# A change to a kernel

A Trainium2 kernel in raw Bass. Each change is traced through the code before it is run; then its result is given, and at the end why.

## The inputs

From the reference program:

~~~python
kernel_name = 'mk_cond_seq_d1_seqx_r4_f1df57'
_drawn_inputs = setup_inputs
def setup_inputs(seed: int=0):
    np.random.seed(seed)
    _w = jnp.asarray
    def _rec_inputs():
        import jax
        import jax.numpy as jnp
        _rk = jax.random.key(seed)
        x = -1.528e-05 + 0.9999 * jax.random.normal(jax.random.fold_in(_rk, 1), (32, 64, 512), jnp.float32)
        _lenS = 64 - jax.random.randint(jax.random.fold_in(_rk, 7), (32,), 0, max(1, 64 // 4) + 1, jnp.int32)
        _lenS2 = 64 - jax.random.randint(jax.random.fold_in(_rk, 8), (32,), 0, max(1, 64 // 4) + 1, jnp.int32)
        itok_B_1_2 = jax.random.randint(jax.random.fold_in(_rk, 11), (32,), 1, 3, jnp.int32)
        return (x, itok_B_1_2)
    x, itok_B_1_2 = _rec_inputs()
    def _L0_cond_setup():
        import jax, jax.numpy as jnp
        import numpy as np
        H = 512
        K = 256
        R = 3
        B = 8
        S = 512
        LN_EPS = 1e-05
        key = jax.random.key(seed)
        ks = jax.random.split(key, 8)
        sd_d = 1.0 / np.sqrt(H)
        sd_u = 1.0 / np.sqrt(K)
        return {'role': jax.random.randint(ks[0], (B,), 0, R), 'hidden_states': jax.random.normal(ks[1], (B, S, H), dtype=jnp.float32), 'W_down': jax.random.uniform(ks[2], (R, H, K), jnp.float32, -sd_d, sd_d), 'b_down': jax.random.uniform(ks[3], (R, K), jnp.float32, -sd_d, sd_d), 'W_up': jax.random.uniform(ks[4], (R, K, H), jnp.float32, -sd_u, sd_u), 'b_up': jax.random.uniform(ks[5], (R, H), jnp.float32, -sd_u, sd_u), 'gamma': jnp.ones((R, H), jnp.float32), 'beta': jnp.zeros((R, H), jnp.float32)}
    _L0_cond_all = _L0_cond_setup()
    _L0_cond_in = {k: v for k, v in _L0_cond_all.items() if k in ('W_down', 'b_down', 'W_up', 'b_up', 'gamma', 'beta')}
    del _L0_cond_all
    return {'x': x, 'itok_B_1_2': itok_B_1_2, 'L0_cond_W_down': _L0_cond_in['W_down'], 'L0_cond_b_down': _L0_cond_in['b_down'], 'L0_cond_W_up': _L0_cond_in['W_up'], 'L0_cond_b_up': _L0_cond_in['b_up'], 'L0_cond_gamma': _L0_cond_in['gamma'], 'L0_cond_beta': _L0_cond_in['beta']}
def setup_inputs(seed=0):
    import zlib
    import numpy as np
    out = dict(_drawn_inputs(seed))
    spreads = {'L0_cond_gamma': (1.0, 0.2), 'L0_cond_beta': (0.0, 0.1)}
    factors = {'L0_cond_b_down': 6.659}
    for name, (base, spread) in spreads.items():
        noise = np.random.default_rng([zlib.crc32(name.encode()), seed]).standard_normal(out[name].shape)
        drawn = base * np.exp(spread * noise) if base else spread * noise
        out[name] = jnp.asarray(drawn.astype(out[name].dtype))
    for name, factor in factors.items():
        out[name] = (out[name] * factor).astype(out[name].dtype)
    return out
~~~

## The kernel

This version passes the check below.

~~~python
from contextlib import ExitStack
import concourse.bass as bass
from concourse import mybir
FP32 = mybir.dt.float32
FP32R = mybir.dt.float32r
INT32 = mybir.dt.int32
ALU = mybir.AluOpType
ACT = mybir.ActivationFunctionType
AX = mybir.AxisListType
def adapter_kernel(nc, x, role, w_down, b_down, w_up, b_up, gamma, beta, out):
    B, S, H = x.shape
    R, _, K = w_down.shape
    P = 128
    HC = H // P
    KC = K // P
    DUMMIES = out.shape[0] - B
    N = B + DUMMIES
    T = N * S // P
    PER_TILE = P // S
    EPS = 1e-5
    RING = 4
    FIRST, LAST = 3, T - 3
    ROUNDS = (LAST - FIRST + 1) // RING
    assert PER_TILE == 2 and DUMMIES == 2 and R == 3 and ROUNDS * RING == LAST - FIRST + 1
    with ExitStack() as ctx:
        def sb(name, shape, dt=FP32):
            return ctx.enter_context(nc.sbuf_tensor(name, shape, dt))
        def ps(name, shape, dt=FP32):
            return ctx.enter_context(nc.psum_tensor(name, shape, dt))
        def sem(name):
            return ctx.enter_context(nc.semaphore(name))
        role_raw = sb("role_raw", [N, B], INT32)
        role_f = sb("role_f", [N, N])
        role_of_row = sb("role_of_row", [N, R, N])
        member = sb("member", [N, R, N])
        ones_row = sb("ones_row", [N, R * N])
        seq_no = sb("seq_no", [N, R, N])
        place_no = sb("place_no", [N, 1])
        count = sb("count", [N, R])
        count_i = sb("count_i", [N, R], INT32)
        odd_i = sb("odd_i", [N, R], INT32)
        odd = sb("odd", [N, R])
        rank = sb("rank", [N, R * N])
        hit = sb("hit", [N, R * N])
        hit_no = sb("hit_no", [N, R * N])
        order_col = sb("order_col", [N, 1])
        first_place = sb("first_place", [1, T])
        past_role0 = sb("past_role0", [1, T])
        store_at = sb("store_at", [1, N], INT32)
        load_at = sb("load_at", [1, N], INT32)
        tile_role = sb("tile_role", [1, T], INT32)
        ident = sb("ident", [P, P])
        wd_raw = sb("wd_raw", [P, R, HC * K])
        wu_raw = sb("wu_raw", [P, R, KC * H])
        wd_hi = sb("wd_hi", [P, R * HC * K], FP32R)
        wd_lo = sb("wd_lo", [P, R * HC * K], FP32R)
        wu_hi = sb("wu_hi", [P, R * KC * H], FP32R)
        wu_lo = sb("wu_lo", [P, R * KC * H], FP32R)
        bd_rows = sb("bd_rows", [R * KC, P])
        bd_cols = sb("bd_cols", [P, R * KC])
        bu_rep = sb("bu_rep", [P, R * H])
        gamma_rep = sb("gamma_rep", [P, R * H])
        beta_rep = sb("beta_rep", [P, R * H])
        minus_half = sb("minus_half", [P, 1])
        x_sb = [sb(f"x_sb{i}", [P, H]) for i in range(RING)]
        xb = [sb(f"xb{i}", [P, H]) for i in range(RING)]
        o_sb = [sb(f"o_sb{i}", [P, H]) for i in range(RING)]
        xh = [sb(f"xh{i}", [P, H], FP32R) for i in range(2)]
        xl = [sb(f"xl{i}", [P, H], FP32R) for i in range(2)]
        h_sb = [sb(f"h_sb{i}", [P, K]) for i in range(2)]
        g = [sb(f"g{i}", [P, K]) for i in range(2)]
        gh = [sb(f"gh{i}", [P, K], FP32R) for i in range(2)]
        gl = [sb(f"gl{i}", [P, K], FP32R) for i in range(2)]
        y_sb = [sb(f"y_sb{i}", [P, H]) for i in range(2)]
        ysum = [sb(f"ysum{i}", [P, 1]) for i in range(2)]
        neg_mean = [sb(f"neg_mean{i}", [P, 1]) for i in range(2)]
        sq = sb("sq", [P, H])
        sqsum = [sb(f"sqsum{i}", [P, 1]) for i in range(2)]
        var_eps = [sb(f"var_eps{i}", [P, 1]) for i in range(2)]
        rstd = [sb(f"rstd{i}", [P, 1]) for i in range(2)]
        scaled = [sb(f"scaled{i}", [P, H]) for i in range(2)]
        xT_ps = [ps(f"xT_ps{i}", [P, H]) for i in range(2)]
        h_ps = [ps(f"h_ps{i}", [P, 512]) for i in range(2)]
        hT_ps = [ps(f"hT_ps{i}", [P, 512]) for i in range(2)]
        u_ps = [ps(f"u_ps{i}", [P, H]) for i in range(2)]
        role_loaded = sem("role_loaded")
        consts_ready = sem("consts_ready")
        ident_zeroed = sem("ident_zeroed")
        ident_ready = sem("ident_ready")
        sort_step = sem("sort_step")
        order_row = sem("order_row")
        order_ready = sem("order_ready")
        wd_loaded = [sem(f"wd_loaded{r}") for r in range(R)]
        wu_loaded = [sem(f"wu_loaded{r}") for r in range(R)]
        bd_loaded = sem("bd_loaded")
        bd_turned = sem("bd_turned")
        bd_ready = sem("bd_ready")
        bu_loaded = sem("bu_loaded")
        gamma_loaded = sem("gamma_loaded")
        beta_loaded = sem("beta_loaded")
        wd_hi_ready = sem("wd_hi_ready")
        wd_lo_ready = sem("wd_lo_ready")
        wu_hi_ready = sem("wu_hi_ready")
        wu_lo_ready = sem("wu_lo_ready")
        x_loaded = [sem(f"x_loaded{i}") for i in range(RING)]
        xT_ready = sem("xT_ready")
        xh_ready = sem("xh_ready")
        xl_ready = sem("xl_ready")
        xb_ready = sem("xb_ready")
        h_ready = sem("h_ready")
        h_copied = sem("h_copied")
        hT_ready = sem("hT_ready")
        g_ready = sem("g_ready")
        gh_ready = sem("gh_ready")
        gl_ready = sem("gl_ready")
        u_ready = sem("u_ready")
        y_ready = sem("y_ready")
        mean_ready = sem("mean_ready")
        sq_ready = sem("sq_ready")
        var_ready = sem("var_ready")
        waits_passed = sem("waits_passed")
        rstd_ready = sem("rstd_ready")
        scaled_ready = sem("scaled_ready")
        o_ready = sem("o_ready")
        stored = [sem(f"stored{i}") for i in range(RING)]
        block = ctx.enter_context(nc.Block())
        def all_steps(eng, step):
            for s in range(-2, FIRST):
                step(s, s, lambda t: 0 <= t < T)
            with eng.Fori(0, ROUNDS) as i:
                for j in range(RING):
                    step(i * RING + FIRST + j, FIRST + j, lambda t: True)
            for s in range(LAST + 1, T + 3):
                step(s, s, lambda t: 0 <= t < T)
        @block.sync
        def _(sp):
            sp.dma_start(role_raw[:, :], role.partition_broadcast(N)).then_inc(role_loaded, 16)
            sp.dma_start(bd_rows[:, :], b_down.rearrange("r (c p) -> (r c) p", p=P)).then_inc(bd_loaded, 16)
            sp.wait_ge(order_ready, 2)
            def load(t, n):
                slot = n % RING
                if n >= RING:
                    sp.wait_ge(xT_ready, t - (RING - 1))
                    sp.wait_ge(xb_ready, t - (RING - 1))
                for half in range(PER_TILE):
                    at = sp.value_load(load_at[0:1, bass.ds(t * PER_TILE + half, 1)], min_val=0, max_val=B - 1)
                    sp.dma_start(x_sb[slot][half * S:(half + 1) * S, :],
                                 x[bass.ds(at, 1), :, :].rearrange("b s h -> (b s) h")).then_inc(x_loaded[slot], 16)
            def store(t, n):
                slot = n % RING
                sp.wait_ge(o_ready, t + 1)
                for half in range(PER_TILE):
                    at = sp.value_load(store_at[0:1, bass.ds(t * PER_TILE + half, 1)], min_val=0, max_val=N - 1)
                    sp.dma_start(out[bass.ds(at, 1), :, :].rearrange("b s h -> (b s) h"),
                                 o_sb[slot][half * S:(half + 1) * S, :]).then_inc(stored[slot], 16)
            AHEAD = 4
            for t in range(AHEAD):
                load(t, t)
            for s in range(AHEAD, 8):
                load(s, s)
            with sp.Fori(0, 2) as i:
                for j in range(RING):
                    load(i * RING + 8 + j, 8 + j)
                    store(i * RING + j, j)
            load(16, 16)
            for t in range(8, T):
                store(t, t)
            for slot in range(RING):
                sp.wait_ge(stored[slot], 32 * len(range(slot, T, RING)))
        @block.gpsimd
        def _(pool):
            pool.memset(ident[:, :], 0.0).then_inc(ident_zeroed, 1)
            pool.iota(role_of_row[:, :, :], [[1, R], [0, N]], base=0, channel_multiplier=0,
                      allow_small_or_imprecise_dtypes=True).then_inc(consts_ready, 1)
            pool.iota(seq_no[:, :, :], [[0, R], [1, N]], base=0, channel_multiplier=0,
                      allow_small_or_imprecise_dtypes=True).then_inc(consts_ready, 1)
            pool.iota(place_no[:, :], [[0, 1]], base=1, channel_multiplier=1,
                      allow_small_or_imprecise_dtypes=True).then_inc(consts_ready, 1)
            pool.iota(first_place[:, :], [[PER_TILE, T]], base=0, channel_multiplier=0,
                      allow_small_or_imprecise_dtypes=True).then_inc(consts_ready, 1)
            pool.wait_ge(ident_zeroed, 1)
            pool.affine_select(out=ident[:, :], in_=ident[:, :], compare_op=ALU.not_equal, fill=1.0,
                               base=0, pattern=[[-1, P]], channel_multiplier=1).then_inc(ident_ready, 1)
            pool.memset(minus_half[:, :], -0.5).then_inc(consts_ready, 1)
            pool.dma_start(bu_rep[:, :], b_up.rearrange("r h -> (r h)").partition_broadcast(P)).then_inc(bu_loaded, 16)
            pool.dma_start(gamma_rep[:, :], gamma.rearrange("r h -> (r h)").partition_broadcast(P)).then_inc(gamma_loaded, 16)
            pool.dma_start(beta_rep[:, :], beta.rearrange("r h -> (r h)").partition_broadcast(P)).then_inc(beta_loaded, 16)
            pool.wait_ge(consts_ready, 5)
            pool.wait_ge(order_ready, 3)
            pool.wait_ge(bu_loaded, 16)
            def step(s, n, has):
                if has(n + 2):
                    slot = (n + 2) % RING
                    r = pool.value_load(tile_role[0:1, bass.ds(s + 2, 1)], min_val=0, max_val=R - 1)
                    pool.wait_ge(x_loaded[slot], ((s + 2 - slot) * 8 + 32) if isinstance(s, int) else (s + 2 - slot) * 8 + 32)
                    if n + 2 >= RING:
                        pool.wait_ge(y_ready, s + 2 - (RING - 1))
                    pool.tensor_tensor(xb[slot][:, :], x_sb[slot][:, :], bu_rep[:, bass.ds(r * H, H)],
                                       ALU.add).then_inc(xb_ready, 1)
                if has(n - 2):
                    b = n % 2
                    pool.wait_ge(sq_ready, s - 1)
                    if n - 2 >= 2:
                        pool.wait_ge(o_ready, s - 3)
                    pool.sem_inc(waits_passed, 1)
                    pool.tensor_scalar(var_eps[b][:, :], sqsum[b][:, :], 1.0 / H, EPS, ALU.mult, ALU.add).then_inc(var_ready, 1)
                    pool.wait_ge(var_ready, s - 1)
                    pool.tensor_tensor(rstd[b][:, :], var_eps[b][:, :], minus_half[:, :], ALU.pow).then_inc(rstd_ready, 1)
                if has(n):
                    b = n % 2
                    pool.wait_ge(g_ready, s + 1)
                    if n >= 2:
                        pool.wait_ge(u_ready, s - 1)
                    pool.sem_inc(waits_passed, 1)
                    pool.tensor_copy(gh[b][:, :], g[b][:, :]).then_inc(gh_ready, 1)
                    pool.wait_ge(gh_ready, s + 1)
                    pool.tensor_tensor(gl[b][:, :], g[b][:, :], gh[b][:, :].bitcast(FP32), ALU.subtract).then_inc(gl_ready, 1)
            all_steps(pool, step)
        @block.scalar
        def _(act):
            for r in range(R):
                act.dma_start(wd_raw[:, r, :].rearrange("p (c k) -> p c k", k=K),
                              w_down[r, :, :].rearrange("(c p) k -> p c k", p=P)).then_inc(wd_loaded[r], 16)
            for r in range(R):
                act.dma_start(wu_raw[:, r, :].rearrange("p (c h) -> p c h", h=H),
                              w_up[r, :, :].rearrange("(c p) h -> p c h", p=P)).then_inc(wu_loaded[r], 16)
            for r in range(R):
                act.wait_ge(wd_loaded[r], 16)
                act.activation(wd_hi[:, r * HC * K:(r + 1) * HC * K], wd_raw[:, r, :], ACT.Copy).then_inc(wd_hi_ready, 1)
            act.wait_ge(bd_turned, 1)
            act.activation(bd_cols[:, :], hT_ps[1][:, 0:R * KC], ACT.Copy).then_inc(bd_ready, 1)
            act.wait_ge(bd_ready, 1)
            act.wait_ge(order_ready, 3)
            def step(s, n, has):
                if has(n + 2):
                    b = n % 2
                    act.wait_ge(xT_ready, s + 3)
                    if n + 2 >= 2:
                        act.wait_ge(h_ready, s + 1)
                    act.activation(xh[b][:, :], xT_ps[b][:, :], ACT.Copy).then_inc(xh_ready, 1)
                if n in (-2, -1, 0):
                    r = n + 2
                    act.wait_ge(wu_loaded[r], 16)
                    act.activation(wu_hi[:, r * KC * H:(r + 1) * KC * H], wu_raw[:, r, :], ACT.Copy).then_inc(wu_hi_ready, 1)
                if has(n - 2):
                    b = n % 2
                    act.wait_ge(mean_ready, s - 1)
                    if n - 2 >= 1:
                        act.wait_ge(sq_ready, s - 2)
                    if n - 2 >= 2:
                        act.wait_ge(var_ready, s - 3)
                    act.activation(sq[:, :], y_sb[b][:, :], ACT.Square, bias=neg_mean[b][:, :],
                                   accum_out=sqsum[b][:, :]).then_inc(sq_ready, 1)
                if has(n + 1):
                    b = (n + 1) % 2
                    act.wait_ge(h_ready, s + 2)
                    if n + 1 >= 2:
                        act.wait_ge(hT_ready, s)
                    act.activation(h_sb[b][:, :], h_ps[b][:, 0:K], ACT.Copy).then_inc(h_copied, 1)
                if has(n):
                    b = n % 2
                    r = act.value_load(tile_role[0:1, bass.ds(s, 1)], min_val=0, max_val=R - 1)
                    act.wait_ge(hT_ready, s + 1)
                    if n >= 2:
                        act.wait_ge(gl_ready, s - 1)
                    for c in range(KC):
                        ins = act.activation(g[b][:, c * P:(c + 1) * P], hT_ps[b][:, c * P:(c + 1) * P], ACT.Gelu,
                                             bias=bd_cols[:, bass.ds(r * KC + c, 1)])
                    ins.then_inc(g_ready, 1)
            all_steps(act, step)
        @block.vector
        def _(dve):
            dve.memset(ones_row[:, :], 1.0).then_inc(sort_step, 1)
            dve.wait_ge(role_loaded, 16)
            dve.tensor_scalar(role_f[:, 0:B], role_raw[:, :], 0.0, R - 1.0, ALU.max, ALU.min).then_inc(sort_step, 1)
            dve.wait_ge(sort_step, 2)
            dve.wait_ge(consts_ready, 4)
            dve.tensor_tensor(member[:, :, 0:B], role_f[:, 0:B].unsqueeze(1).broadcast_to([N, R, B]),
                              role_of_row[:, :, 0:B], ALU.is_equal).then_inc(sort_step, 1)
            dve.wait_ge(sort_step, 3)
            dve.reduce_sum(count[:, :], member[:, :, 0:B], axis=AX.X).then_inc(sort_step, 1)
            dve.wait_ge(sort_step, 4)
            dve.tensor_copy(count_i[:, :], count[:, :]).then_inc(sort_step, 1)
            dve.wait_ge(sort_step, 5)
            dve.tensor_scalar(odd_i[:, :], count_i[:, :], 1, None, ALU.bitwise_and).then_inc(sort_step, 1)
            dve.wait_ge(sort_step, 6)
            dve.tensor_copy(odd[:, :], odd_i[:, :]).then_inc(sort_step, 1)
            dve.wait_ge(sort_step, 7)
            dve.tensor_tensor(role_f[:, B:B + 1], odd[:, 0:1], odd[:, 1:2], ALU.is_lt).then_inc(sort_step, 1)
            dve.scalar_tensor_tensor(role_f[:, B + 1:B + 2], odd[:, 2:3], 2.0, odd[:, 1:2], ALU.mult, ALU.max).then_inc(sort_step, 1)
            dve.wait_ge(sort_step, 9)
            dve.tensor_tensor(member[:, :, B:N], role_f[:, B:N].unsqueeze(1).broadcast_to([N, R, DUMMIES]),
                              role_of_row[:, :, B:N], ALU.is_equal).then_inc(sort_step, 1)
            dve.wait_ge(sort_step, 10)
            flat = member[:, :, :].rearrange("p r n -> p (r n)")
            dve.tensor_tensor_scan(rank[:, :], ones_row[:, :], flat, 0.0, ALU.mult, ALU.add).then_inc(sort_step, 1)
            dve.wait_ge(sort_step, 11)
            dve.scalar_tensor_tensor(hit[:, :], rank[:, :], place_no[:, 0:1], flat, ALU.is_equal, ALU.mult).then_inc(sort_step, 1)
            dve.wait_ge(sort_step, 12)
            dve.scalar_tensor_tensor(hit_no[:, :], hit[:, :], 1.0, seq_no[:, :, :].rearrange("p r n -> p (r n)"),
                                     ALU.mult, ALU.mult, accum_out=order_col[:, :]).then_inc(sort_step, 1)
            dve.tensor_scalar(past_role0[:, :], first_place[:, :], rank[0:1, N - 1:N], None, ALU.is_ge).then_inc(sort_step, 1)
            dve.wait_ge(sort_step, 14)
            dve.scalar_tensor_tensor(tile_role[:, :], first_place[:, :], rank[0:1, 2 * N - 1:2 * N], past_role0[:, :],
                                     ALU.is_ge, ALU.add)
            dve.wait_ge(order_row, 1)
            dve.tensor_scalar(load_at[:, :], hT_ps[0][0:1, 0:N], B - 1.0, None, ALU.min).then_inc(order_ready, 1)
            dve.tensor_copy(store_at[:, :], hT_ps[0][0:1, 0:N]).then_inc(order_ready, 2)
            for r in range(R):
                dve.wait_ge(wd_hi_ready, r + 1)
                cols = slice(r * HC * K, (r + 1) * HC * K)
                dve.tensor_tensor(wd_lo[:, cols], wd_raw[:, r, :], wd_hi[:, cols].bitcast(FP32), ALU.subtract).then_inc(wd_lo_ready, 1)
            dve.wait_ge(gamma_loaded, 16)
            dve.wait_ge(beta_loaded, 16)
            def step(s, n, has):
                if has(n + 2):
                    b = n % 2
                    dve.wait_ge(xh_ready, s + 3)
                    dve.tensor_tensor(xl[b][:, :], xT_ps[b][:, :], xh[b][:, :].bitcast(FP32), ALU.subtract).then_inc(xl_ready, 1)
                if n in (-2, -1, 0):
                    r = n + 2
                    dve.wait_ge(wu_hi_ready, r + 1)
                    cols = slice(r * KC * H, (r + 1) * KC * H)
                    dve.tensor_tensor(wu_lo[:, cols], wu_raw[:, r, :], wu_hi[:, cols].bitcast(FP32), ALU.subtract).then_inc(wu_lo_ready, 1)
                if has(n - 2):
                    b, slot = n % 2, (n - 2) % RING
                    dve.wait_ge(u_ready, s - 1)
                    dve.wait_ge(xb_ready, s - 1)
                    if n - 2 >= 2:
                        dve.wait_ge(sq_ready, s - 3)
                        dve.wait_ge(scaled_ready, s - 3)
                    dve.scalar_tensor_tensor(y_sb[b][:, :], u_ps[b][:, :], 1.0, xb[slot][:, :], ALU.mult, ALU.add,
                                             accum_out=ysum[b][:, :]).then_inc(y_ready, 1)
                if has(n - 3):
                    b = (n - 3) % 2
                    r = dve.value_load(tile_role[0:1, bass.ds(s - 3, 1)], min_val=0, max_val=R - 1)
                    if n - 3 >= 2:
                        dve.wait_ge(o_ready, s - 4)
                    dve.wait_ge(mean_ready, s - 2)
                    dve.scalar_tensor_tensor(scaled[b][:, :], y_sb[b][:, :], neg_mean[b][:, :],
                                             gamma_rep[:, bass.ds(r * H, H)], ALU.add, ALU.mult).then_inc(scaled_ready, 1)
                if has(n - 2):
                    b = n % 2
                    dve.wait_ge(y_ready, s - 1)
                    dve.tensor_scalar(neg_mean[b][:, :], ysum[b][:, :], -1.0 / H, None, ALU.mult).then_inc(mean_ready, 1)
                if has(n - 3):
                    b, slot = (n - 3) % 2, (n - 3) % RING
                    dve.wait_ge(rstd_ready, s - 2)
                    dve.wait_ge(scaled_ready, s - 2)
                    if n - 3 >= RING:
                        dve.wait_ge(stored[slot], (s - 3 - slot) * 8)
                    dve.scalar_tensor_tensor(o_sb[slot][:, :], scaled[b][:, :], rstd[b][:, :],
                                             beta_rep[:, bass.ds(r * H, H)], ALU.mult, ALU.add).then_inc(o_ready, 1)
            all_steps(dve, step)
        @block.tensor
        def _(pe):
            pe.wait_ge(ident_ready, 1)
            pe.wait_ge(bd_loaded, 16)
            pe.transpose(hT_ps[1][:, 0:R * KC], bd_rows[:, :], ident[0:R * KC, 0:R * KC]).then_inc(bd_turned, 1)
            pe.wait_ge(sort_step, 13)
            pe.matmul(hT_ps[0][0:1, 0:N], order_col[:, :], ident[0:N, 0:N], start=True, stop=True).then_inc(order_row, 1)
            pe.wait_ge(order_ready, 3)
            pe.wait_ge(bd_ready, 1)
            def step(s, n, has):
                if has(n + 2):
                    b, slot = n % 2, (n + 2) % RING
                    pe.wait_ge(x_loaded[slot], (s + 2 - slot) * 8 + 32)
                    if n + 2 >= 2:
                        pe.wait_ge(xl_ready, s + 1)
                    for c in range(HC):
                        ins = pe.transpose(xT_ps[b][:, c * P:(c + 1) * P], x_sb[slot][:, c * P:(c + 1) * P], ident[:, :])
                    ins.then_inc(xT_ready, 1)
                if has(n + 1):
                    b = (n + 1) % 2
                    r = pe.value_load(tile_role[0:1, bass.ds(s + 1, 1)], min_val=0, max_val=R - 1)
                    if n + 1 == 0:
                        pe.wait_ge(wd_lo_ready, R)
                    pe.wait_ge(xl_ready, s + 2)
                    if n + 1 >= 2:
                        pe.wait_ge(h_copied, s)
                    for c in range(HC):
                        cols = slice(c * P, (c + 1) * P)
                        w = bass.ds(r * (HC * K) + c * K, K)
                        pe.matmul(h_ps[b][:, 0:K], xh[b][:, cols], wd_hi[:, w], start=(c == 0), stop=False)
                        pe.matmul(h_ps[b][:, 0:K], xh[b][:, cols], wd_lo[:, w], start=False, stop=False)
                        ins = pe.matmul(h_ps[b][:, 0:K], xl[b][:, cols], wd_hi[:, w], start=False, stop=(c == HC - 1))
                    ins.then_inc(h_ready, 1)
                if has(n):
                    b = n % 2
                    pe.wait_ge(h_copied, s + 1)
                    if n >= 2:
                        pe.wait_ge(g_ready, s - 1)
                    for c in range(KC):
                        ins = pe.transpose(hT_ps[b][:, c * P:(c + 1) * P], h_sb[b][:, c * P:(c + 1) * P], ident[:, :])
                    ins.then_inc(hT_ready, 1)
                if has(n - 1):
                    b = (n - 1) % 2
                    r = pe.value_load(tile_role[0:1, bass.ds(s - 1, 1)], min_val=0, max_val=R - 1)
                    if n - 1 == 0:
                        pe.wait_ge(wu_lo_ready, R)
                    pe.wait_ge(gl_ready, s)
                    if n - 1 >= 2:
                        pe.wait_ge(y_ready, s - 2)
                    for c in range(KC):
                        cols = slice(c * P, (c + 1) * P)
                        w = bass.ds(r * (KC * H) + c * H, H)
                        pe.matmul(u_ps[b][:, :], gh[b][:, cols], wu_hi[:, w], start=(c == 0), stop=False)
                        pe.matmul(u_ps[b][:, :], gh[b][:, cols], wu_lo[:, w], start=False, stop=False)
                        ins = pe.matmul(u_ps[b][:, :], gl[b][:, cols], wu_hi[:, w], start=False, stop=(c == KC - 1))
                    ins.then_inc(u_ready, 1)
            all_steps(pe, step)
_INS = ["x", "itok_B_1_2", "L0_cond_W_down", "L0_cond_b_down", "L0_cond_W_up", "L0_cond_b_up",
        "L0_cond_gamma", "L0_cond_beta"]
def kernel(**inputs):
    import numpy as _np
    import concourse.bacc as _bacc
    from concourse import mybir as _mybir
    from concourse.bass_utils import run_bass_kernel_spmd as _run
    nc = _bacc.Bacc("TRN2", target_bir_lowering=False, num_devices=1)
    arrays, args = {}, []
    for name in _INS:
        a = _np.ascontiguousarray(inputs[name])
        arrays[f"in_{name}"] = a
        args.append(nc.dram_tensor(f"in_{name}", a.shape, _mybir.dt.from_np(a.dtype), kind="ExternalInput").ap())
    b, s, h = inputs["x"].shape
    args.append(nc.dram_tensor("out_y", (b + 2, s, h), _mybir.dt.float32, kind="ExternalOutput").ap())
    adapter_kernel(nc, *args)
    r = _run(nc, [arrays], core_ids=[0])
    return r.results[0]["out_y"][:b]
~~~

## The check

Each version is built for the chip and then run in the instruction-level simulator with its race detector on. The run must end, and the outputs must be finite and agree with the reference within bounds. A version can fail by a data race, a semaphore race, a deadlock, NaN or inf, wrong values, a read of memory that it has not written, or a refusal by the build. The simulator fills memory that was never written with NaN and refuses most reads of bytes that still belong to an earlier tile.

## Change 1, to the kernel above

~~~diff
--- before.py
+++ after.py
@@ -36,18 +36,17 @@
         ones_row = sb("ones_row", [N, R * N])
         seq_no = sb("seq_no", [N, R, N])
         place_no = sb("place_no", [N, 1])
-        count = sb("count", [N, R])
         count_i = sb("count_i", [N, R], INT32)
-        odd_i = sb("odd_i", [N, R], INT32)
-        odd = sb("odd", [N, R])
+        odd = sb("odd", [N, R], INT32)
         rank = sb("rank", [N, R * N])
-        hit = sb("hit", [N, R * N])
+        member_no = sb("member_no", [N, R * N])
         hit_no = sb("hit_no", [N, R * N])
         order_col = sb("order_col", [N, 1])
         first_place = sb("first_place", [1, T])
         past_role0 = sb("past_role0", [1, T])
+        load_pair = sb("load_pair", [1, N])
+        load_at = sb("load_at", [1, T], INT32)
         store_at = sb("store_at", [1, N], INT32)
-        load_at = sb("load_at", [1, N], INT32)
         tile_role = sb("tile_role", [1, T], INT32)
         ident = sb("ident", [P, P])
         wd_raw = sb("wd_raw", [P, R, HC * K])
@@ -64,7 +63,7 @@
         minus_half = sb("minus_half", [P, 1])
         x_sb = [sb(f"x_sb{i}", [P, H]) for i in range(RING)]
         xb = [sb(f"xb{i}", [P, H]) for i in range(RING)]
-        o_sb = [sb(f"o_sb{i}", [P, H]) for i in range(RING)]
+        o_sb = sb("o_sb", [P, T * H])
         xh = [sb(f"xh{i}", [P, H], FP32R) for i in range(2)]
         xl = [sb(f"xl{i}", [P, H], FP32R) for i in range(2)]
         h_sb = [sb(f"h_sb{i}", [P, K]) for i in range(2)]
@@ -122,7 +121,7 @@
         rstd_ready = sem("rstd_ready")
         scaled_ready = sem("scaled_ready")
         o_ready = sem("o_ready")
-        stored = [sem(f"stored{i}") for i in range(RING)]
+        stored = sem("stored")
         block = ctx.enter_context(nc.Block())
         def all_steps(eng, step):
             for s in range(-2, FIRST):
@@ -132,41 +131,52 @@
                     step(i * RING + FIRST + j, FIRST + j, lambda t: True)
             for s in range(LAST + 1, T + 3):
                 step(s, s, lambda t: 0 <= t < T)
+        def from_table(eng, table, at, most):
+            return nc.values_load(table[0:1, bass.ds(at, 1)], engines=[eng.engine], min_val=0, max_val=most,
+                                  skip_runtime_bounds_check_because="the sorting makes it so")
         @block.sync
         def _(sp):
             sp.dma_start(role_raw[:, :], role.partition_broadcast(N)).then_inc(role_loaded, 16)
+            for r in range(R):
+                sp.dma_start(wd_raw[:, r, :].rearrange("p (c k) -> p c k", k=K),
+                             w_down[r, :, :].rearrange("(c p) k -> p c k", p=P)).then_inc(wd_loaded[r], 16)
             sp.dma_start(bd_rows[:, :], b_down.rearrange("r (c p) -> (r c) p", p=P)).then_inc(bd_loaded, 16)
-            sp.wait_ge(order_ready, 2)
+            sp.wait_ge(order_ready, 1)
             def load(t, n):
                 slot = n % RING
+                pair = from_table(sp, load_at, t, B * B - 1)
                 if n >= RING:
                     sp.wait_ge(xT_ready, t - (RING - 1))
                     sp.wait_ge(xb_ready, t - (RING - 1))
-                for half in range(PER_TILE):
-                    at = sp.value_load(load_at[0:1, bass.ds(t * PER_TILE + half, 1)], min_val=0, max_val=B - 1)
+                for half, at in enumerate((pair // B, pair % B)):
                     sp.dma_start(x_sb[slot][half * S:(half + 1) * S, :],
                                  x[bass.ds(at, 1), :, :].rearrange("b s h -> (b s) h")).then_inc(x_loaded[slot], 16)
             def store(t, n):
-                slot = n % RING
+                at = from_table(sp, store_at, t * PER_TILE, N - 1)
                 sp.wait_ge(o_ready, t + 1)
-                for half in range(PER_TILE):
-                    at = sp.value_load(store_at[0:1, bass.ds(t * PER_TILE + half, 1)], min_val=0, max_val=N - 1)
-                    sp.dma_start(out[bass.ds(at, 1), :, :].rearrange("b s h -> (b s) h"),
-                                 o_sb[slot][half * S:(half + 1) * S, :]).then_inc(stored[slot], 16)
-            AHEAD = 4
-            for t in range(AHEAD):
+                sp.dma_start(out[bass.ds(at, 1), :, :].rearrange("b s h -> (b s) h"),
+                             o_sb[0:S, bass.ds(t * H, H)]).then_inc(stored, 16)
+            load(0, 0)
+            load(1, 1)
+            for r in range(R):
+                sp.dma_start(wu_raw[:, r, :].rearrange("p (c h) -> p c h", h=H),
+                             w_up[r, :, :].rearrange("(c p) h -> p c h", p=P)).then_inc(wu_loaded[r], 16)
+            load(2, 2)
+            sp.dma_start(bu_rep[:, :], b_up.rearrange("r h -> (r h)").partition_broadcast(P)).then_inc(bu_loaded, 16)
+            load(3, 3)
+            sp.dma_start(gamma_rep[:, :], gamma.rearrange("r h -> (r h)").partition_broadcast(P)).then_inc(gamma_loaded, 16)
+            load(4, 4)
+            sp.dma_start(beta_rep[:, :], beta.rearrange("r h -> (r h)").partition_broadcast(P)).then_inc(beta_loaded, 16)
+            for t in range(5, 2 * RING):
                 load(t, t)
-            for s in range(AHEAD, 8):
-                load(s, s)
-            with sp.Fori(0, 2) as i:
+            with sp.Fori(0, (T - 1) // RING - 2) as i:
                 for j in range(RING):
-                    load(i * RING + 8 + j, 8 + j)
+                    load((i + 2) * RING + j, 2 * RING + j)
                     store(i * RING + j, j)
-            load(16, 16)
-            for t in range(8, T):
+            load(T - 1, T - 1)
+            for t in range(T - 1 - 2 * RING, T):
                 store(t, t)
-            for slot in range(RING):
-                sp.wait_ge(stored[slot], 32 * len(range(slot, T, RING)))
+            sp.wait_ge(stored, 16 * N)
         @block.gpsimd
         def _(pool):
             pool.memset(ident[:, :], 0.0).then_inc(ident_zeroed, 1)
@@ -182,16 +192,13 @@
             pool.affine_select(out=ident[:, :], in_=ident[:, :], compare_op=ALU.not_equal, fill=1.0,
                                base=0, pattern=[[-1, P]], channel_multiplier=1).then_inc(ident_ready, 1)
             pool.memset(minus_half[:, :], -0.5).then_inc(consts_ready, 1)
-            pool.dma_start(bu_rep[:, :], b_up.rearrange("r h -> (r h)").partition_broadcast(P)).then_inc(bu_loaded, 16)
-            pool.dma_start(gamma_rep[:, :], gamma.rearrange("r h -> (r h)").partition_broadcast(P)).then_inc(gamma_loaded, 16)
-            pool.dma_start(beta_rep[:, :], beta.rearrange("r h -> (r h)").partition_broadcast(P)).then_inc(beta_loaded, 16)
             pool.wait_ge(consts_ready, 5)
             pool.wait_ge(order_ready, 3)
             pool.wait_ge(bu_loaded, 16)
             def step(s, n, has):
                 if has(n + 2):
                     slot = (n + 2) % RING
-                    r = pool.value_load(tile_role[0:1, bass.ds(s + 2, 1)], min_val=0, max_val=R - 1)
+                    r = from_table(pool, tile_role, s + 2, R - 1)
                     pool.wait_ge(x_loaded[slot], ((s + 2 - slot) * 8 + 32) if isinstance(s, int) else (s + 2 - slot) * 8 + 32)
                     if n + 2 >= RING:
                         pool.wait_ge(y_ready, s + 2 - (RING - 1))
@@ -200,30 +207,17 @@
                 if has(n - 2):
                     b = n % 2
                     pool.wait_ge(sq_ready, s - 1)
-                    if n - 2 >= 2:
-                        pool.wait_ge(o_ready, s - 3)
                     pool.sem_inc(waits_passed, 1)
                     pool.tensor_scalar(var_eps[b][:, :], sqsum[b][:, :], 1.0 / H, EPS, ALU.mult, ALU.add).then_inc(var_ready, 1)
                     pool.wait_ge(var_ready, s - 1)
                     pool.tensor_tensor(rstd[b][:, :], var_eps[b][:, :], minus_half[:, :], ALU.pow).then_inc(rstd_ready, 1)
                 if has(n):
                     b = n % 2
-                    pool.wait_ge(g_ready, s + 1)
-                    if n >= 2:
-                        pool.wait_ge(u_ready, s - 1)
-                    pool.sem_inc(waits_passed, 1)
-                    pool.tensor_copy(gh[b][:, :], g[b][:, :]).then_inc(gh_ready, 1)
                     pool.wait_ge(gh_ready, s + 1)
                     pool.tensor_tensor(gl[b][:, :], g[b][:, :], gh[b][:, :].bitcast(FP32), ALU.subtract).then_inc(gl_ready, 1)
             all_steps(pool, step)
         @block.scalar
         def _(act):
-            for r in range(R):
-                act.dma_start(wd_raw[:, r, :].rearrange("p (c k) -> p c k", k=K),
-                              w_down[r, :, :].rearrange("(c p) k -> p c k", p=P)).then_inc(wd_loaded[r], 16)
-            for r in range(R):
-                act.dma_start(wu_raw[:, r, :].rearrange("p (c h) -> p c h", h=H),
-                              w_up[r, :, :].rearrange("(c p) h -> p c h", p=P)).then_inc(wu_loaded[r], 16)
             for r in range(R):
                 act.wait_ge(wd_loaded[r], 16)
                 act.activation(wd_hi[:, r * HC * K:(r + 1) * HC * K], wd_raw[:, r, :], ACT.Copy).then_inc(wd_hi_ready, 1)
@@ -232,6 +226,10 @@
             act.wait_ge(bd_ready, 1)
             act.wait_ge(order_ready, 3)
             def step(s, n, has):
+                if has(n):
+                    r = from_table(act, tile_role, s, R - 1)
+                if has(n - 3):
+                    store_to = from_table(act, store_at, (s - 3) * PER_TILE + 1, N - 1)
                 if has(n + 2):
                     b = n % 2
                     act.wait_ge(xT_ready, s + 3)
@@ -239,16 +237,14 @@
                         act.wait_ge(h_ready, s + 1)
                     act.activation(xh[b][:, :], xT_ps[b][:, :], ACT.Copy).then_inc(xh_ready, 1)
                 if n in (-2, -1, 0):
-                    r = n + 2
-                    act.wait_ge(wu_loaded[r], 16)
-                    act.activation(wu_hi[:, r * KC * H:(r + 1) * KC * H], wu_raw[:, r, :], ACT.Copy).then_inc(wu_hi_ready, 1)
+                    rr = n + 2
+                    act.wait_ge(wu_loaded[rr], 16)
+                    act.activation(wu_hi[:, rr * KC * H:(rr + 1) * KC * H], wu_raw[:, rr, :], ACT.Copy).then_inc(wu_hi_ready, 1)
                 if has(n - 2):
                     b = n % 2
                     act.wait_ge(mean_ready, s - 1)
                     if n - 2 >= 1:
                         act.wait_ge(sq_ready, s - 2)
-                    if n - 2 >= 2:
-                        act.wait_ge(var_ready, s - 3)
                     act.activation(sq[:, :], y_sb[b][:, :], ACT.Square, bias=neg_mean[b][:, :],
                                    accum_out=sqsum[b][:, :]).then_inc(sq_ready, 1)
                 if has(n + 1):
@@ -259,7 +255,6 @@
                     act.activation(h_sb[b][:, :], h_ps[b][:, 0:K], ACT.Copy).then_inc(h_copied, 1)
                 if has(n):
                     b = n % 2
-                    r = act.value_load(tile_role[0:1, bass.ds(s, 1)], min_val=0, max_val=R - 1)
                     act.wait_ge(hT_ready, s + 1)
                     if n >= 2:
                         act.wait_ge(gl_ready, s - 1)
@@ -267,6 +262,15 @@
                         ins = act.activation(g[b][:, c * P:(c + 1) * P], hT_ps[b][:, c * P:(c + 1) * P], ACT.Gelu,
                                              bias=bd_cols[:, bass.ds(r * KC + c, 1)])
                     ins.then_inc(g_ready, 1)
+                if has(n - 3):
+                    act.wait_ge(o_ready, s - 2)
+                    act.dma_start(out[bass.ds(store_to, 1), :, :].rearrange("b s h -> (b s) h"),
+                                  o_sb[S:P, bass.ds((s - 3) * H, H)]).then_inc(stored, 16)
+                if has(n):
+                    act.wait_ge(g_ready, s + 1)
+                    if n >= 2:
+                        act.wait_ge(u_ready, s - 1)
+                    act.activation(gh[b][:, :], g[b][:, :], ACT.Copy).then_inc(gh_ready, 1)
             all_steps(act, step)
         @block.vector
         def _(dve):
@@ -278,41 +282,64 @@
             dve.tensor_tensor(member[:, :, 0:B], role_f[:, 0:B].unsqueeze(1).broadcast_to([N, R, B]),
                               role_of_row[:, :, 0:B], ALU.is_equal).then_inc(sort_step, 1)
             dve.wait_ge(sort_step, 3)
-            dve.reduce_sum(count[:, :], member[:, :, 0:B], axis=AX.X).then_inc(sort_step, 1)
+            with nc.allow_low_precision(reason="counts up to B are exact"):
+                dve.reduce_sum(count_i[:, :], member[:, :, 0:B], axis=AX.X).then_inc(sort_step, 1)
             dve.wait_ge(sort_step, 4)
-            dve.tensor_copy(count_i[:, :], count[:, :]).then_inc(sort_step, 1)
+            dve.tensor_scalar(odd[:, :], count_i[:, :], 1, None, ALU.bitwise_and).then_inc(sort_step, 1)
             dve.wait_ge(sort_step, 5)
-            dve.tensor_scalar(odd_i[:, :], count_i[:, :], 1, None, ALU.bitwise_and).then_inc(sort_step, 1)
-            dve.wait_ge(sort_step, 6)
-            dve.tensor_copy(odd[:, :], odd_i[:, :]).then_inc(sort_step, 1)
-            dve.wait_ge(sort_step, 7)
             dve.tensor_tensor(role_f[:, B:B + 1], odd[:, 0:1], odd[:, 1:2], ALU.is_lt).then_inc(sort_step, 1)
             dve.scalar_tensor_tensor(role_f[:, B + 1:B + 2], odd[:, 2:3], 2.0, odd[:, 1:2], ALU.mult, ALU.max).then_inc(sort_step, 1)
-            dve.wait_ge(sort_step, 9)
+            dve.wait_ge(sort_step, 7)
             dve.tensor_tensor(member[:, :, B:N], role_f[:, B:N].unsqueeze(1).broadcast_to([N, R, DUMMIES]),
                               role_of_row[:, :, B:N], ALU.is_equal).then_inc(sort_step, 1)
-            dve.wait_ge(sort_step, 10)
+            dve.wait_ge(sort_step, 8)
             flat = member[:, :, :].rearrange("p r n -> p (r n)")
             dve.tensor_tensor_scan(rank[:, :], ones_row[:, :], flat, 0.0, ALU.mult, ALU.add).then_inc(sort_step, 1)
-            dve.wait_ge(sort_step, 11)
-            dve.scalar_tensor_tensor(hit[:, :], rank[:, :], place_no[:, 0:1], flat, ALU.is_equal, ALU.mult).then_inc(sort_step, 1)
-            dve.wait_ge(sort_step, 12)
-            dve.scalar_tensor_tensor(hit_no[:, :], hit[:, :], 1.0, seq_no[:, :, :].rearrange("p r n -> p (r n)"),
-                                     ALU.mult, ALU.mult, accum_out=order_col[:, :]).then_inc(sort_step, 1)
+            dve.tensor_tensor(member_no[:, :], flat, seq_no[:, :, :].rearrange("p r n -> p (r n)"), ALU.mult).then_inc(sort_step, 1)
+            dve.wait_ge(sort_step, 10)
+            dve.scalar_tensor_tensor(hit_no[:, :], rank[:, :], place_no[:, 0:1], member_no[:, :],
+                                     ALU.is_equal, ALU.mult, accum_out=order_col[:, :]).then_inc(sort_step, 1)
             dve.tensor_scalar(past_role0[:, :], first_place[:, :], rank[0:1, N - 1:N], None, ALU.is_ge).then_inc(sort_step, 1)
-            dve.wait_ge(sort_step, 14)
+            dve.wait_ge(order_row, 1)
+            dve.tensor_scalar(load_pair[:, :], hT_ps[0][0:1, 0:N], B - 1.0, None, ALU.min).then_inc(sort_step, 1)
+            dve.wait_ge(sort_step, 13)
+            dve.scalar_tensor_tensor(load_at[:, :], load_pair[:, 0:N:2], float(B), load_pair[:, 1:N:2],
+                                     ALU.mult, ALU.add).then_inc(order_ready, 1)
+            dve.tensor_copy(store_at[:, :], hT_ps[0][0:1, 0:N]).then_inc(order_ready, 1)
             dve.scalar_tensor_tensor(tile_role[:, :], first_place[:, :], rank[0:1, 2 * N - 1:2 * N], past_role0[:, :],
-                                     ALU.is_ge, ALU.add)
-            dve.wait_ge(order_row, 1)
-            dve.tensor_scalar(load_at[:, :], hT_ps[0][0:1, 0:N], B - 1.0, None, ALU.min).then_inc(order_ready, 1)
-            dve.tensor_copy(store_at[:, :], hT_ps[0][0:1, 0:N]).then_inc(order_ready, 2)
+                                     ALU.is_ge, ALU.add).then_inc(order_ready, 1)
             for r in range(R):
                 dve.wait_ge(wd_hi_ready, r + 1)
                 cols = slice(r * HC * K, (r + 1) * HC * K)
                 dve.tensor_tensor(wd_lo[:, cols], wd_raw[:, r, :], wd_hi[:, cols].bitcast(FP32), ALU.subtract).then_inc(wd_lo_ready, 1)
-            dve.wait_ge(gamma_loaded, 16)
-            dve.wait_ge(beta_loaded, 16)
             def step(s, n, has):
+                if has(n - 3):
+                    r = from_table(dve, tile_role, s - 3, R - 1)
+                if has(n - 2):
+                    b, slot = n % 2, (n - 2) % RING
+                    dve.wait_ge(u_ready, s - 1)
+                    dve.wait_ge(xb_ready, s - 1)
+                    dve.scalar_tensor_tensor(y_sb[b][:, :], u_ps[b][:, :], 1.0, xb[slot][:, :], ALU.mult, ALU.add,
+                                             accum_out=ysum[b][:, :]).then_inc(y_ready, 1)
+                if has(n - 3):
+                    b = (n - 3) % 2
+                    if n - 3 == 0:
+                        dve.wait_ge(gamma_loaded, 16)
+                    dve.wait_ge(mean_ready, s - 2)
+                    dve.scalar_tensor_tensor(scaled[b][:, :], y_sb[b][:, :], neg_mean[b][:, :],
+                                             gamma_rep[:, bass.ds(r * H, H)], ALU.add, ALU.mult).then_inc(scaled_ready, 1)
+                if has(n - 2):
+                    b = n % 2
+                    dve.wait_ge(y_ready, s - 1)
+                    dve.tensor_scalar(neg_mean[b][:, :], ysum[b][:, :], -1.0 / H, None, ALU.mult).then_inc(mean_ready, 1)
+                if has(n - 3):
+                    b = (n - 3) % 2
+                    if n - 3 == 0:
+                        dve.wait_ge(beta_loaded, 16)
+                    dve.wait_ge(rstd_ready, s - 2)
+                    dve.wait_ge(scaled_ready, s - 2)
+                    dve.scalar_tensor_tensor(o_sb[:, bass.ds((s - 3) * H, H)], scaled[b][:, :], rstd[b][:, :],
+                                             beta_rep[:, bass.ds(r * H, H)], ALU.mult, ALU.add).then_inc(o_ready, 1)
                 if has(n + 2):
                     b = n % 2
                     dve.wait_ge(xh_ready, s + 3)
@@ -322,42 +349,13 @@
                     dve.wait_ge(wu_hi_ready, r + 1)
                     cols = slice(r * KC * H, (r + 1) * KC * H)
                     dve.tensor_tensor(wu_lo[:, cols], wu_raw[:, r, :], wu_hi[:, cols].bitcast(FP32), ALU.subtract).then_inc(wu_lo_ready, 1)
-                if has(n - 2):
-                    b, slot = n % 2, (n - 2) % RING
-                    dve.wait_ge(u_ready, s - 1)
-                    dve.wait_ge(xb_ready, s - 1)
-                    if n - 2 >= 2:
-                        dve.wait_ge(sq_ready, s - 3)
-                        dve.wait_ge(scaled_ready, s - 3)
-                    dve.scalar_tensor_tensor(y_sb[b][:, :], u_ps[b][:, :], 1.0, xb[slot][:, :], ALU.mult, ALU.add,
-                                             accum_out=ysum[b][:, :]).then_inc(y_ready, 1)
-                if has(n - 3):
-                    b = (n - 3) % 2
-                    r = dve.value_load(tile_role[0:1, bass.ds(s - 3, 1)], min_val=0, max_val=R - 1)
-                    if n - 3 >= 2:
-                        dve.wait_ge(o_ready, s - 4)
-                    dve.wait_ge(mean_ready, s - 2)
-                    dve.scalar_tensor_tensor(scaled[b][:, :], y_sb[b][:, :], neg_mean[b][:, :],
-                                             gamma_rep[:, bass.ds(r * H, H)], ALU.add, ALU.mult).then_inc(scaled_ready, 1)
-                if has(n - 2):
-                    b = n % 2
-                    dve.wait_ge(y_ready, s - 1)
-                    dve.tensor_scalar(neg_mean[b][:, :], ysum[b][:, :], -1.0 / H, None, ALU.mult).then_inc(mean_ready, 1)
-                if has(n - 3):
-                    b, slot = (n - 3) % 2, (n - 3) % RING
-                    dve.wait_ge(rstd_ready, s - 2)
-                    dve.wait_ge(scaled_ready, s - 2)
-                    if n - 3 >= RING:
-                        dve.wait_ge(stored[slot], (s - 3 - slot) * 8)
-                    dve.scalar_tensor_tensor(o_sb[slot][:, :], scaled[b][:, :], rstd[b][:, :],
-                                             beta_rep[:, bass.ds(r * H, H)], ALU.mult, ALU.add).then_inc(o_ready, 1)
             all_steps(dve, step)
         @block.tensor
         def _(pe):
             pe.wait_ge(ident_ready, 1)
             pe.wait_ge(bd_loaded, 16)
             pe.transpose(hT_ps[1][:, 0:R * KC], bd_rows[:, :], ident[0:R * KC, 0:R * KC]).then_inc(bd_turned, 1)
-            pe.wait_ge(sort_step, 13)
+            pe.wait_ge(sort_step, 11)
             pe.matmul(hT_ps[0][0:1, 0:N], order_col[:, :], ident[0:N, 0:N], start=True, stop=True).then_inc(order_row, 1)
             pe.wait_ge(order_ready, 3)
             pe.wait_ge(bd_ready, 1)
@@ -372,7 +370,7 @@
                     ins.then_inc(xT_ready, 1)
                 if has(n + 1):
                     b = (n + 1) % 2
-                    r = pe.value_load(tile_role[0:1, bass.ds(s + 1, 1)], min_val=0, max_val=R - 1)
+                    r = from_table(pe, tile_role, s + 1, R - 1)
                     if n + 1 == 0:
                         pe.wait_ge(wd_lo_ready, R)
                     pe.wait_ge(xl_ready, s + 2)
@@ -395,7 +393,7 @@
                     ins.then_inc(hT_ready, 1)
                 if has(n - 1):
                     b = (n - 1) % 2
-                    r = pe.value_load(tile_role[0:1, bass.ds(s - 1, 1)], min_val=0, max_val=R - 1)
+                    r = from_table(pe, tile_role, s - 1, R - 1)
                     if n - 1 == 0:
                         pe.wait_ge(wu_lo_ready, R)
                     pe.wait_ge(gl_ready, s)
~~~

### Trace

**Step 1, the hunks in order.**
1. Buffers: `count`, `odd_i` and `hit` go, `odd` becomes INT32, and `member_no` and `load_pair` arrive. `load_at` becomes [1, T], and `o_sb` becomes one [P, T*H] tensor.
2. `stored` becomes a single semaphore.
3. `from_table` replaces `value_load`.
4. SP now issues all weight loads. It fetches both rows from `pair` and stores only the lower half, ending on `16 * N`.
5. Pool loses its DMAs, the `o_ready` wait, and the `gh` copy with its two waits.
6. ACT loses its loads and the `var_ready` wait. It gains early table reads, the upper-half store and the `gh` copy.
7. DVE's sort is shortened, with renumbered `sort_step` and `order_ready`. Its step is reordered and drops waits on `sq_ready`, `scaled_ready`, `o_ready` and `stored`.
8. PE waits `sort_step` 11.

**Step 2, sizes.** B=32, N=34, T=17, and rounds run s=3..14. `o_sb` grows from 8192 to 34816 bytes per partition. The six weight buffers take 73728, the three replicated rows 18432, x and xb 16384, and the remaining large tiles about 27 KB. The sum is near 170 KB. The Trainium skill's SBUF page gives about 208 KiB usable, so it fits.

**Step 3, sort counts.** The increments are memset 1, `role_f` 2, `member` 3, `count_i` 4, `odd` 5, two dummy roles 6 and 7, dummy `member` 8, `rank` 9, `member_no` 10, `hit_no` 11, `past_role0` 12, `load_pair` 13. Each wait (2, 3, 4, 5, 7, 8, 10, 13) covers what the next line reads. PE's `wait_ge(sort_step, 11)` covers `order_col`. `seq_no` and `place_no` are covered by `consts_ready` 4.

**Step 4, sort values.** Does dropping `hit` alter the answer? Before, it was (rank==place)\*member\*seq; now it is (rank==place)\*`member_no` with `member_no` = member\*seq, the same product. The `reduce_sum` into INT32 sits under `allow_low_precision`, with counts at most 32. `bitwise_and` runs int32 to int32. `is_lt` and the mult/max read int32 0 or 1, which VectorE converts exactly. `load_pair[:, 0:N:2]` has 17 elements, matching `load_at`. Its largest value is 31*32+31 = 1023 = `B * B - 1`, and `//` and `%` by 32 give both rows back.

**Step 5, `order_ready`.** The increments are `load_at` 1, `store_at` 2, `tile_role` 3. SP waits only for 1, yet `store` reads `store_at`. Is that covered? `store(0, 0)` comes after `load(4, 4)`, whose `sp.wait_ge(xT_ready, 1)` depends on PE, which passed `order_ready` 3. ACT, Pool and PE all wait for 3. DVE's first table read, at n=3, follows its `xh_ready` waits, and ACT passed 3 before those. PE overwrites `hT_ps[0]` only after 3, when both PSUM reads have finished.

**Step 6, SP trips.** `load` covers 0..7, then (i+2)\*4+j = 8..15, then 16. `store` covers 0..7 in the loop and 8..16 after it. The final value is 17 increments of 16 from SP plus 17 from ACT = 544 = 16*34. The only wait asks for the whole total, so no partial count can satisfy it. `load(4)` needs `xb_ready` 1, hence `bu_loaded`, issued before it. `beta` is issued after `load(4)` but first needed at n=3. `store(t)` follows `load(t+8)`, while o of tile t needs only tiles near t+5. No cycle appears.

**Step 7, DVE's new order as a possible deadlock.** At step s=6, y needs u of tile 4. PE makes it in step 5, needing gl 4 from Pool step 4, which needs `gh` 4 at the end of ACT step 4. ACT step 4 waits `o_ready` 2 (tile 1), produced in DVE step 4. PE step 5 also needs xl of tile 6, made at the end of DVE step 4. DVE's o of tile 3 needs rstd 3 from Pool step 5, needing sq 3 from ACT step 5, which needs the mean from DVE step 5. ACT step 6's store needs o 3 from DVE step 6, whose supporters are all from step 5. Every dependency points to an earlier place.

**Step 8, `gh` on ACT.** Writing `gh[b]` for tile s follows `gl_ready` s-1 and `u_ready` s-1, so Pool's and PE's reads of tile s-2 are over. Pool's `gl` keeps only `wait_ge(gh_ready, s + 1)`. ACT waited `g_ready` s+1 and `u_ready` s-1 before issuing that copy, so both removed waits are inherited. ACT Copy into FP32R is already how `xh` is made. `r` survives to the Gelu because the weight hunk uses `rr`.

**Step 9, removed waits around rstd and sqsum.** Can Pool overwrite `rstd[b]` of tile s-4 early? It waits `sq_ready` s-1. ACT issued that Square in step s, after `act.wait_ge(o_ready, s - 2)` of step s-1, which is count s-3 and includes tile s-4. For s=6 this is `o_ready` 3, tiles 0..2. The same wait shows tile s-4's `var_eps` read finished, which protects `sqsum[b]` and `var_eps[b]`.

**Step 10, removed waits on DVE.** Writing `y_sb[b]` for tile s-2 needs sq and scaled of tile s-4. DVE step s-1 waited `rstd_ready` s-3, which implies that sq, and `scaled_ready` s-3. It also waited `mean_ready` s-3, protecting `ysum`. Writing `scaled[b]` for tile s-3 needs o of tile s-5 finished. `u_ready` s-1 brings ACT's step s-2 wait, `o_ready` s-4, through gh, gl and u.

**Step 11, the last trip.** At s=19 there is no y, so that chain is missing: tile 16's `scaled[0]` against o of tile 14, read in step 17. Step 19 waits `mean_ready` 17, set by the `neg_mean` of step 18, which DVE runs after that o. The skill's PSUM page calls VectorE's queue strict FIFO, and the VectorE page starts the next operation only once the pipe is empty. The earlier read is therefore over. The passing kernel also left `tile_role` without an increment, relying on a later DVE completion.

**Step 12, remaining accesses.** `o_sb` has a fresh slice per tile, so the `stored` wait has nothing to protect. `n - 3 == 0` holds at j=0 of every round and simply repeats a satisfied wait. gamma and beta each have their wait before first use. Nobody waits on `waits_passed`. DMAs with a register offset on the SBUF side, and the signature of `values_load`, rest on the builder, whose lines are not printed.

**Step 13, weighing.** No fault was followed to a failure. The riskiest new access is Pool's unguarded rewrite of `rstd[b]`, closed by `act.wait_ge(o_ready, s - 2)` ahead of the next Square. Residual doubt lies with the builder calls and the last-trip WAR. The forecast is a pass.

Verdict before the run: it passes the check (chance of passing: 82 in 100).

### Result

The version passed the check.

## Why change 1 passed

A near version failed with a data race:

~~~text
RaceCondition: Single-core race (core 0)
WRITE(o_sb0) without proper synchronization with prior op READ(o_sb0) that updates stored0 to 16, but this WRITE only waited on stored0 >= 0. The prior op is SDMA packets on HWDGE queue of Activation (qActDynamicHW) engines 0,1,2,3,4,5,6,7,8,9,10,11,12,13,14,15 (#0 on engine 0).
[cut]
~~~

From that version to this one (the hunks that bear on the fault; 6 others are left out):

~~~diff
--- before.py
+++ after.py
@@ -64,5 +64,5 @@
         x_sb = [sb(f"x_sb{i}", [P, H]) for i in range(RING)]
         xb = [sb(f"xb{i}", [P, H]) for i in range(RING)]
-        o_sb = [sb(f"o_sb{i}", [P, H]) for i in range(RING)]
+        o_sb = sb("o_sb", [P, T * H])
         xh = [sb(f"xh{i}", [P, H], FP32R) for i in range(2)]
         xl = [sb(f"xl{i}", [P, H], FP32R) for i in range(2)]
@@ -153,9 +153,8 @@
                                  x[bass.ds(at, 1), :, :].rearrange("b s h -> (b s) h")).then_inc(x_loaded[slot], 16)
             def store(t, n):
-                slot = n % RING
                 at = from_table(sp, store_at, t * PER_TILE, N - 1)
                 sp.wait_ge(o_ready, t + 1)
                 sp.dma_start(out[bass.ds(at, 1), :, :].rearrange("b s h -> (b s) h"),
-                             o_sb[slot][0:S, :]).then_inc(stored[slot], 16)
+                             o_sb[0:S, bass.ds(t * H, H)]).then_inc(stored, 16)
             load(0, 0)
             load(1, 1)
@@ -270,8 +264,7 @@
                     ins.then_inc(g_ready, 1)
                 if has(n - 3):
-                    slot = (n - 3) % RING
                     act.wait_ge(o_ready, s - 2)
                     act.dma_start(out[bass.ds(store_to, 1), :, :].rearrange("b s h -> (b s) h"),
-                                  o_sb[slot][S:P, :]).then_inc(stored[slot], 16)
+                                  o_sb[S:P, bass.ds((s - 3) * H, H)]).then_inc(stored, 16)
                 if has(n):
                     act.wait_ge(g_ready, s + 1)
@@ -346,12 +334,10 @@
                     dve.tensor_scalar(neg_mean[b][:, :], ysum[b][:, :], -1.0 / H, None, ALU.mult).then_inc(mean_ready, 1)
                 if has(n - 3):
-                    b, slot = (n - 3) % 2, (n - 3) % RING
+                    b = (n - 3) % 2
                     if n - 3 == 0:
                         dve.wait_ge(beta_loaded, 16)
                     dve.wait_ge(rstd_ready, s - 2)
                     dve.wait_ge(scaled_ready, s - 2)
-                    if n - 3 >= RING:
-                        dve.wait_ge(stored[slot], (s - 3 - slot) * 8)
-                    dve.scalar_tensor_tensor(o_sb[slot][:, :], scaled[b][:, :], rstd[b][:, :],
+                    dve.scalar_tensor_tensor(o_sb[:, bass.ds((s - 3) * H, H)], scaled[b][:, :], rstd[b][:, :],
                                              beta_rep[:, bass.ds(r * H, H)], ALU.mult, ALU.add).then_inc(o_ready, 1)
                 if has(n + 2):
~~~

The easiest break was reuse of `o_sb`: a store still reading a buffer while VectorE writes a later tile into it. `o_sb = sb("o_sb", [P, T * H])` with `bass.ds((s - 3) * H, H)` gives each of the 17 tiles its own slice, so no output bytes are written twice.

The near version had four buffers and the guard `if n - 3 >= RING`. Inside the `Fori`, `n` is the Python value 3 to 6, so `n - 3` is 0 to 3 and no wait is emitted. Tile 4 (s=7) rewrites slot 0 unguarded, which fits "only waited on stored0 >= 0". The prior read is on the Activation queue: the `act.dma_start` of `o_sb[slot][S:P, :]`. The pair is likely tile 0's store against tile 4's write. The rule comes from the message: that write needed the read's completion.

The guard stands in the first kernel too. There SP issued both halves, and VectorE began step 7 with `xl` of tile 9, whose load SP issued after store 0. The DMA page says that, within one queue of one engine, a later completion means the earlier descriptor has finished reading. That likely protected it; a store on the Activation queue has no such later load.

The trace in hindsight. The forecast was right. Step 12 decided it: "fresh slice per tile" is the real reason, though the trace never saw that the old guard emits nothing inside the loop.

Step 11 is false in "starts the next operation only once the pipe is empty": the VectorE page adds that an operation that is not held starts earlier. Its counts hold: 17 for `mean_ready`, tile 14 read in step 17.

Step 12's builder doubts (`values_load`, register offsets on the SBUF side) rested on unprinted lines; the build and the run accepted them. The checker also accepted the last-trip reuse of `scaled[0]`; that settles nothing about the chip.

To carry over. When a store moves to another DMA queue, check whether its buffer's reuse wait is really emitted inside the loop, since a Python guard on `n` can drop it, or whether each tile has its own bytes.
